# A change to a kernel

A Trainium2 kernel in Tile for eight cores. Each change is traced through the code before it is run; then its result is given, and at the end why.

## The inputs

From the reference program:

~~~python
kernel_name = 'mk_macaron_d1_jaxref_r8_542a7a'
_drawn_inputs = setup_float32
def setup_float32(seed: int=0):
    np.random.seed(seed)
    _w = jnp.asarray
    def _L0_attn_setup():
        import jax, jax.numpy as jnp
        import numpy as np
        B, L, D, H = (4, 128, 128, 16)
        HD = D // H
        MAX_LEN = 128
        SCALE = HD ** 0.5
        def _rel_idx(seq_len):
            r = jnp.arange(seq_len)
            dist = r[None, :] - r[:, None]
            return jnp.clip(dist, -MAX_LEN, MAX_LEN) + MAX_LEN
        key = jax.random.key(0)
        ks = jax.random.split(key, 7)
        sd = 1.0 / np.sqrt(D)
        x = jax.random.normal(ks[0], (B, L, D), dtype=jnp.float32)
        Wq = jax.random.normal(ks[1], (D, D), dtype=jnp.float32) * sd
        Wk = jax.random.normal(ks[2], (D, D), dtype=jnp.float32) * sd
        Wv = jax.random.normal(ks[3], (D, D), dtype=jnp.float32) * sd
        Wo = jax.random.normal(ks[4], (D, D), dtype=jnp.float32) * sd
        pek = jax.random.normal(ks[5], (2 * MAX_LEN + 1, HD), dtype=jnp.float32) / np.sqrt(HD)
        pev = jax.random.normal(ks[6], (2 * MAX_LEN + 1, HD), dtype=jnp.float32) / np.sqrt(HD)
        return {'x': x, 'Wq': Wq, 'Wk': Wk, 'Wv': Wv, 'Wo': Wo, 'pek': pek, 'pev': pev}
    _L0_attn_in = _L0_attn_setup()
    def _L0_ffn_setup():
        import jax, jax.numpy as jnp
        import numpy as np
        B, S, D = (4, 512, 128)
        DD = 4 * D
        N_EXPERTS = 8
        CAPACITY = 1.0
        LN_EPS = 1e-05
        key = jax.random.key(0)
        ks = jax.random.split(key, 8)
        s1 = 1.0 / np.sqrt(D)
        s2 = 1.0 / np.sqrt(DD)
        return {'x': jax.random.normal(ks[0], (B, S, D), jnp.float32), 'gate_w': jax.random.normal(ks[1], (N_EXPERTS, D), jnp.float32) * 0.02, 'ln_w': jnp.ones((D,), jnp.float32), 'ln_b': jnp.zeros((D,), jnp.float32), 'fc1s': jax.random.normal(ks[2], (N_EXPERTS, DD, D), jnp.float32) * s1, 'b1s': jax.random.normal(ks[3], (N_EXPERTS, DD), jnp.float32) * s1, 'fc2s': jax.random.normal(ks[4], (N_EXPERTS, D, DD), jnp.float32) * s2, 'b2s': jax.random.normal(ks[5], (N_EXPERTS, D), jnp.float32) * s2}
    _L0_ffn_in = _L0_ffn_setup()
    _d = {'L0_attn_x': _L0_attn_in['x'], 'L0_attn_Wq': _L0_attn_in['Wq'], 'L0_attn_Wk': _L0_attn_in['Wk'], 'L0_attn_Wv': _L0_attn_in['Wv'], 'L0_attn_Wo': _L0_attn_in['Wo'], 'L0_attn_pek': _L0_attn_in['pek'], 'L0_attn_pev': _L0_attn_in['pev'], 'L0_ffn_gate_w': _L0_ffn_in['gate_w'], 'L0_ffn_ln_w': _L0_ffn_in['ln_w'], 'L0_ffn_ln_b': _L0_ffn_in['ln_b'], 'L0_ffn_fc1s': _L0_ffn_in['fc1s'], 'L0_ffn_b1s': _L0_ffn_in['b1s'], 'L0_ffn_fc2s': _L0_ffn_in['fc2s'], 'L0_ffn_b2s': _L0_ffn_in['b2s']}
    _x0 = _d['L0_attn_x']
    _d['L0_attn_x'] = jax.random.normal(jax.random.fold_in(jax.random.key(0), 1), (16, 256, 128), dtype=_x0.dtype)
    del _x0
    return _d
def setup_float32(seed=0):
    import zlib
    import numpy as np
    out = dict(_drawn_inputs(seed))
    spreads = {'L0_ffn_ln_w': (1.0, 0.6), 'L0_ffn_ln_b': (0.0, 0.8)}
    factors = {'L0_ffn_b1s': 8.0, 'L0_ffn_b2s': 8.0}
    for name, (base, spread) in spreads.items():
        noise = np.random.default_rng([zlib.crc32(name.encode()), seed]).standard_normal(out[name].shape)
        drawn = base * np.exp(spread * noise) if base else spread * noise
        out[name] = jnp.asarray(drawn.astype(out[name].dtype))
    for name, factor in factors.items():
        out[name] = (out[name] * factor).astype(out[name].dtype)
    return out
def setup_inputs():
    return {k: jnp.asarray(v).astype(jnp.bfloat16) for k, v in setup_float32(0).items()}
~~~

## The kernel

This version passes the check below. Parts that the changes do not touch are left out, as marked.

~~~python
import numpy as np
import concourse.bass as bass
from concourse import mybir
F32 = mybir.dt.float32
F16 = mybir.dt.float16
BF = mybir.dt.bfloat16
ACT = mybir.ActivationFunctionType
ALU = mybir.AluOpType
AX = mybir.AxisListType
GROUPS = [list(range(8))]
EPS = 1e-5
ROUNDS = 6
WAYS = 17
STAGE = 3
# ... lines 15 to 23 left out
def bcast(ap, dim, n):
    return ap.unsqueeze(dim).broadcast_to(list(ap.shape[:dim]) + [n] + list(ap.shape[dim:]))
def setup(k):
    nc, tc, cst, stg, ps, ins = k.nc, k.tc, k.cst, k.stg, k.ps, k.ins
    k.x_sb = cst.tile([128, 4, 128], BF, name="x_sb")
    fc1n = stg.tile([128, 4, 128], BF, name="fc1n")
    fc2n = stg.tile([128, 512], BF, name="fc2n")
    gln = stg.tile([10, 128], BF, name="gln")
    b1n = stg.tile([8, 512], BF, name="b1n")
    b2n = stg.tile([8, 128], BF, name="b2n")
    wn = {n: stg.tile([128, 128], BF, name="n" + n) for n in ("Wq", "Wk", "Wv", "Wo")}
    ekn = stg.tile([128, 3, 2, 64], BF, name="ekn")
    pvn = stg.tile([128, 2048], BF, name="pvn")
# ... lines 37 to 44 left out
    for n in ("Wq", "Wk", "Wv", "Wo"):
        nc.sync.dma_start(out=wn[n][:], in_=ins["L0_attn_" + n][:, :])
    tab = nc.dram_tensor("pe_tab", [2, 391, 8], BF)
    for t, n in enumerate(("L0_attn_pek", "L0_attn_pev")):
# ... lines 49 to 51 left out
    k.idb = cst.tile([128, 128], BF, name="idb")
    nc.gpsimd.memset(k.idb[:], 0.0)
    nc.gpsimd.affine_select(k.idb[:], k.idb[:], pattern=[[-1, 128]], compare_op=ALU.not_equal, fill=1.0, base=0, channel_multiplier=1)
    k.idf = cst.tile([128, 128], F32, name="idf")
    nc.gpsimd.memset(k.idf[:], 0.0)
    nc.gpsimd.affine_select(k.idf[:], k.idf[:], pattern=[[-1, 128]], compare_op=ALU.not_equal, fill=1.0, base=0, channel_multiplier=1)
    k.blk = cst.tile([128, 128], F32, name="blk")
    nc.gpsimd.memset(k.blk[:], 1.0)
    bv = k.blk[:].rearrange("p (j s) -> p j s", s=8)
    nc.gpsimd.affine_select(bv, bv, pattern=[[-8, 16], [0, 8]], compare_op=ALU.is_ge, fill=0.0, base=0, channel_multiplier=1)
    nc.gpsimd.affine_select(bv, bv, pattern=[[8, 16], [0, 8]], compare_op=ALU.is_ge, fill=0.0, base=7, channel_multiplier=-1)
    hm = k.blk[:].rearrange("p (h s) -> p h s", s=8)[:, :, 0]
    k.hmr = stg.tile([128, 16], F32, name="hmr")
    nc.gpsimd.memset(k.hmr[:], 1.0)
    nc.gpsimd.affine_select(k.hmr[:], k.hmr[:], pattern=[[8, 16]], compare_op=ALU.is_ge, fill=0.0, base=-120, channel_multiplier=1)
    nc.gpsimd.affine_select(k.hmr[:], k.hmr[:], pattern=[[-8, 16]], compare_op=ALU.is_ge, fill=0.0, base=127, channel_multiplier=-1)
    jint = stg.tile([128, 1], mybir.dt.int32, name="jint")
    nc.gpsimd.iota(jint[:], pattern=[[0, 1]], base=8, channel_multiplier=1)
    k.mhalf = cst.tile([128, 8], F32, name="mhalf")
    nc.vector.memset(k.mhalf[:], -0.5)
    ones = stg.tile([128, 128], BF, name="ones")
    nc.vector.memset(ones[:], 1.0)
    k.ones1 = cst.tile([1, 128], F32, name="ones1")
    nc.vector.memset(k.ones1[:], 1.0)
# ... lines 76 to 89 stand in the diff
    gl = cst.tile([128, 10], F32, name="gl")
    k.gwB = cst.tile([128, 8], BF, name="gwB")
    k.gsum = cst.tile([128, 8], F32, name="gsum")
    k.gwT, k.lnT = gl[:, 0:8], gl[:, 8:10]
    def gate_consts():
        tg = ps.tile([128, 10], BF, name="tg", tag="sm")
        nc.tensor.transpose(tg[:], gln[:], k.idb[0:10, 0:10])
        nc.vector.tensor_copy(k.gwB[:], tg[:, 0:8])
        nc.vector.tensor_copy(gl[:], tg[:])
        gs = ps.tile([128, 8], F32, name="gs", tag="sm")
        nc.tensor.matmul(gs[:], lhsT=ones[:], rhs=k.gwB[:], start=True, stop=True)
        nc.vector.tensor_copy(k.gsum[:], gs[:])
    k.gate_consts = gate_consts
    def send1():
        cc, s1 = k.cc, k.sems.pop(0)
        i1 = cc.remote_dma_broadcast_einops(k.W1[:], w1[:], remote_sem=s1, repeat="R p f -> S p R f")
# ... lines 106 to 112 stand in the diff
        nc.scalar.copy(w2[:], t2[:].rearrange("p a f -> p (a f)"))
        cc, s2 = k.cc, k.sems.pop(0)
        i2 = cc.remote_dma_broadcast_einops(k.W2[:], w2[:], remote_sem=s2, repeat="R p f -> S p R f")
        cc.wait_inc(s2, i2, acquire=[k.W2[:]])
    k.send2 = send2
    def tables():
        k.sel = cst.tile([8, 128], F32, name="sel")
        nc.vector.tensor_copy(k.sel[:].rearrange("r (j s) -> r j s", s=8), bcast(k.idf[0:8, 0:8], 1, 16))
        k.b16 = cst.tile([128, 16], F16, name="b16")
        nc.vector.tensor_copy(k.b16[:], hm)
        nc.vector.tensor_scalar(jint[:], jint[:], 3, None, op0=ALU.logical_shift_right)
        jf = stg.tile([128, 1], F32, name="jf")
        nc.vector.tensor_copy(jf[:], jint[:])
        k.jst = cst.tile([128, ROUNDS], F32, name="jst")
        for r in range(ROUNDS):
            nc.vector.tensor_scalar(k.jst[:, r:r + 1], jf[:], float(WAYS) ** -(r + 1), None, op0=ALU.mult)
# ... lines 129 to 135 stand in the diff
        nc.vector.tensor_copy(k.b1T[:], tb1[:])
    k.biases = biases
    def tps(dst, src, rows, cols, tag="sm"):
        t = ps.tile([cols, rows], BF, name="tp", tag=tag)
        nc.tensor.transpose(t[:], src, k.idb[0:rows, 0:rows])
        nc.vector.tensor_copy(dst, t[:])
    def consts_a():
        im = stg.tile([32, 4], F32, name="im")
        nc.vector.tensor_reduce(im[:], k.idf[0:32, 0:32].rearrange("p (e i) -> p i e", i=4), axis=AX.X, op=ALU.max)
        b2p = ps.tile([32, 128], F32, name="b2p", tag="sm")
        rep = stg.tile([8, 32], BF, name="rep")
        nc.vector.tensor_copy(rep[:].rearrange("p (e i) -> p e i", i=4), bcast(k.idf[0:8, 0:8], 2, 4))
# ... lines 148 to 157 stand in the diff
        nc.vector.tensor_reduce(mr[:], k.hmr[:].rearrange("p (c m) -> p m c", m=8), axis=AX.X, op=ALU.max)
        k.mrev = cst.tile([128, 64], F32, name="mrev")
        nc.vector.tensor_copy(k.mrev[:].rearrange("p (q r) -> p q r", r=8), bcast(mr[:], 1, 8))
        k.bm = cst.tile([128, 2], F32, name="bm")
        nc.vector.tensor_reduce(k.bm[:], hm.rearrange("p (r b s) -> p b r s", b=2, s=2), axis=AX.XY, op=ALU.max)
        rbm = stg.tile([128, 8], F32, name="rbm")
        nc.vector.tensor_reduce(rbm[:], hm.rearrange("p (c s) -> p c s", s=2), axis=AX.X, op=ALU.max)
        hs = stg.tile([128, 16], F32, name="hs")
# ... lines 166 to 177 stand in the diff
            nc.sync.dma_start(out=ekn[:, :, c, :], in_=bass.AP(tensor=ta.tensor, offset=ta.offset, ap=[[8, 128], [1024, 3], [1, 64]]))
        nc.sync.dma_start(out=pvn[:], in_=bass.AP(tensor=ta.tensor, offset=ta.offset + 391 * 8 + 56, ap=[[8, 128], [1, 2048]]))
        k.PVS = cst.tile([128, 64, 33], BF, name="PVS")
# ... lines 181 to 191 stand in the diff
        t = ps.tile([128, 3, 128], BF, name="tek", tag="sm")
        for t_ in range(3):
# ... lines 194 to 212 stand in the diff
        k.nc.tensor.matmul(t[:], lhsT=k.idb[:], rhs=k.xT0[:].rearrange("p i t -> p (i t)"), start=True, stop=True, skip_group_check=True)
def stats(k, x, two):
    nc, wk = k.nc, k.wk
    st = wk.tile([128, 4, 6], F32, name="bst", tag="bst")
    mv = wk.tile([128, 4, 2], F32, name="bmv", tag="bmv")
    for i in range(4):
        nc.vector.bn_stats(st[:, i, :], x[:, i, :])
    for i in range(4):
        nc.vector.bn_aggr(mv[:, i, :], st[:, i, :])
    ve = wk.tile([128, 2, 4], F32, name="ve", tag="ve")
    nc.vector.tensor_scalar(ve[:, 0], mv[:, :, 1], EPS, None, op0=ALU.add)
    n = 1
    if two:
        nc.vector.scalar_tensor_tensor(ve[:, 1], ve[:, 0], EPS, mv[:, :, 1], op0=ALU.mult, op1=ALU.add)
        n = 2
    rs = wk.tile([128, 2, 4], F32, name="rs", tag="rs")
    for a in reversed(range(n)):
        nc.gpsimd.tensor_tensor(rs[:, a], ve[:, a], k.mhalf[:, 0:4], op=ALU.pow)
    return mv, rs
# ... lines 232 to 237 stand in the diff
    lg = ps.tile([128, 4, 8], F32, name="lg", tag="sm")
# ... lines 239 to 253 stand in the diff
        else:
# ... lines 255 to 268 stand in the diff
    sm = wk.tile([128, 4], F32, name="sm_", tag="sm_")
    nc.vector.tensor_reduce(sm[:], ex[:], axis=AX.X, op=ALU.add)
# ... lines 271 to 296 stand in the diff
    ljs = wk.tile([128, ROUNDS], F32, name="ljs", tag="ljs")
    w = wk.tile([128, 8, 4], F32, name="w", tag="w")
    wT = wk.tile([32, 128], BF, name="wT", tag="wT")
    def compare(r):
        jk = wk.tile([128, 512], BF, name="jk", tag="jk")
        nc.vector.tensor_scalar(jk[:], sr[:], th[:, r:r + 1], None, op0=ALU.is_ge, op1=ALU.add, accum_out=cn[:, r:r + 1])
        if r + 1 < ROUNDS:
            nc.vector.tensor_tensor(ljs[:, r:r + 1], lo[:, r:r + 1], k.jst[:, r + 1:r + 2], op=ALU.add)
    def spread():
        srp = ps.tile([128, 512], F32, name="srp", tag="sm")
        nc.tensor.matmul(srp[:], lhsT=k.sel[:], rhs=rcv[:], start=True, stop=True)
        nc.vector.tensor_copy(sr[:], srp[:])
        compare(0)
    def count(r):
        step = float(WAYS) ** -(r + 1)
        c = ps.tile([128, 16], F32, name="c", tag="sm")
        nc.tensor.matmul(c[:], lhsT=cn[:, r:r + 1].broadcast_to([128, 128]), rhs=k.b16[:], start=True, stop=True)
        ge = wk.tile([128, 16], F32, name="ge", tag="ge")
        nc.vector.tensor_scalar(ge[:], c[:], 511.5, None, op0=ALU.is_ge, op1=ALU.add, accum_out=n[:, r:r + 1])
        if r + 1 < ROUNDS:
            nc.vector.tensor_scalar(th[:, r + 1:r + 2], n[:, r:r + 1], step, ljs[:, r:r + 1], op0=ALU.mult, op1=ALU.add)
        nc.vector.tensor_scalar(lo[:, r + 1:r + 2], n[:, r:r + 1], step, lo[:, r:r + 1], op0=ALU.mult, op1=ALU.add)
        if r + 1 < ROUNDS:
            compare(r + 1)
        else:
            inc = cc.remote_dma_broadcast_einops(tr[:], lo[0:1, ROUNDS:ROUNDS + 1], remote_sem=st, repeat="R p c -> S p (R c)")
            cc.wait_inc(st, inc, acquire=[tr[:]])
    def weigh():
        tb = ps.tile([128, 8], F32, name="tb", tag="sm")
        nc.tensor.matmul(tb[:], lhsT=k.ones1[:], rhs=tr[:], start=True, stop=True)
        nc.vector.tensor_tensor(w[:], p[:], bcast(tb[:], 2, 4), op=ALU.is_ge)
        nc.vector.tensor_tensor(w[:], w[:], p[:], op=ALU.mult)
    def weigh_t():
        wTp = ps.tile([32, 128], F32, name="wTp", tag="sm")
        nc.tensor.transpose(wTp[:], w[:].rearrange("p e i -> p (e i)"), k.idf[:])
        nc.vector.tensor_copy(wT[:], wTp[:])
    oe = wk.tile([128, 8, 4, 128], BF, name="oe", tag="oe")
    os = wk.tile([128, 8, 4, 128], BF, name="os", tag="os")
    wb = [bcast(w[:, e, :], 2, 128) for e in range(8)]
    hs, hT, o = {}, {}, {}
    def up(u):
        e, f = u // 2, u % 2
        hs[u] = h = ps.tile([128, 2, 512], F32, name="h", tag="big")
        for j in range(2):
            a = 2 * f + j
            nc.tensor.matmul(h[:, j, :], lhsT=k.W1[:, e, 128 * a:128 * a + 128], rhs=yT[:], start=True, stop=True)
    def gelu(u):
        e, f = u // 2, u % 2
        if f == 0:
            hT[e] = wk.tile([128, 4, 512], BF, name="hT", tag="hT", bufs=3)
        for j in range(2):
            a = 2 * f + j
# ... lines 349 to 358 stand in the diff
                nc.tensor.matmul(o[e][:, i, :], lhsT=hT[e][:, a, i * 128:(i + 1) * 128], rhs=k.W2[:, e, 128 * a:128 * a + 128],
                                 start=(a == 0 and i == 0), stop=(a == 3), skip_group_check=True)
# ... lines 361 to 384 stand in the diff
        if u % 2 and e < 6:
            nc.vector.tensor_copy(oe[:, e], o[e])
        if u == 13:
            nc.vector.tensor_tensor(os[:, 6], o[6], wb[6], op=ALU.mult)
            for e in range(4):
                (nc.gpsimd if e < 2 else nc.vector).tensor_tensor(os[:, e], oe[:, e], wb[e], op=ALU.mult)
    for e in (4, 5):
        for i in range(4):
            nc.scalar.activation(os[:, e, i], oe[:, e, i], ACT.Copy, scale=w[:, e, i:i + 1])
    if first:
        nc.scalar.activation(k.warm[:], hT[7][0:1, 3, 0:1], ACT.Exp)
    acc = ps.tile([128, 512], F32, name="acc", tag="sm")
# ... lines 397 to 406 stand in the diff
def attention(k, x, x2T):
    nc, wk, ps = k.nc, k.wk, k.ps
    mv, rs = stats(k, x, False)
    x1p = ps.tile([128, 4, 128], F32, name="x1p", tag="sm")
# ... lines 411 to 417 stand in the diff
    xb = wk.tile([128, 4, 128], BF, name="xb", tag="yn")
    for i in range(4):
        if i % 2 == 0:
# ... lines 421 to 430 stand in the diff
    nc.scalar.copy(xTv[:, 1:4:2], tpx[:, 1:4:2])
    xh = xT[:].rearrange("d (b f q) -> d f b q", b=2, f=2)
    qp = ps.tile([128, 2, 256], F32, name="qp", tag="sm")
# ... lines 434 to 453 stand in the diff
        if eng == "v":
            nc.vector.tensor_scalar(QH[:, f, h], src, k.mcol[:, h:h + 1], None, op0=ALU.mult)
        else:
            nc.scalar.activation(QH[:, f, h], src, ACT.Copy, scale=k.mcol[:, h:h + 1])
# ... lines 458 to 473 stand in the diff
    for half in range(2):
        for kt in range(half + 1):
            P[half, kt] = wk.tile([128, 128, 32], BF, name="P%d%d" % (half, kt), tag="P", bufs=3)
    units = [(u, kt, t) for u in range(4) for kt in reversed(range(u // 2 + 1)) for t in range(2)]
    Ss = {}
    def scores(n):
        u, kt, t = units[n]
        q0 = 64 * u + 32 * t
        Ss[n] = S = ps.tile([128, 2, 512], F32, name="S", tag="big")
        Sc = S[:].rearrange("p c (q b h) -> p c b q h", b=2, h=8)
        for b in range(2):
            for c in range(2):
                nc.tensor.matmul(Sc[:, c, b], lhsT=KTv[64 * c:64 * c + 64, kt, b],
                                 rhs=QH[64 * c:64 * c + 64, u // 2, :, b, q0 % 128:q0 % 128 + 32].rearrange("p h q -> p q h"),
                                 start=(b == 0), stop=False, skip_group_check=True, tile_position=(64 * c, 0))
        for j in range(4):
            q = q0 + 8 * j
            w0 = 128 * kt - q + 255
            for c in range(2):
                nc.tensor.matmul(S[:, c, 128 * j:128 * j + 128], lhsT=k.EK[64 * c:64 * c + 64, w0:w0 + 128],
                                 rhs=QX[64 * c:64 * c + 64, q:q + 8].rearrange("p q b h -> p (q b h)"), start=False, stop=True,
                                 skip_group_check=True, tile_position=(64 * c, 0))
    def exps(n):
        u, kt, t = units[n]
        half = u // 2
        qh = 64 * (u % 2) + 32 * t
        Pt = P[half, kt][:, qh:qh + 32, :]
        nc.scalar.activation(Pt.rearrange("p q (b c h) -> p c (q b) h", b=2, c=2), Ss[n][:].rearrange("p c (x h) -> p c x h", h=8), ACT.Exp, scale=float(8.0 ** -0.5))
# ... lines 502 to 539 stand in the diff
            for r in range(4):
                for t in range(2):
                    nc.tensor.matmul(rc[:, b, :, r], lhsT=k.SelZ[:, 2 * r + b].rearrange("p h d -> p (h d)"), rhs=rh[:, t, 32 * half:32 * half + 32],
                                     start=(t == 0), stop=(t == 1), skip_group_check=True)
        rcs = wk.tile([128, 2, 128], F32, name="rcs", tag="rcs", bufs=2)
        (nc.vector.tensor_copy if half == 0 else nc.scalar.copy)(rcs[:], rc[:].rearrange("p b q r -> p b (q r)"))
        nc.vector.tensor_tensor(OT[:, :, 128 * half:128 * half + 128], O[half][:], rcs[:], op=ALU.mult)
# ... lines 547 to 553 stand in the diff
            nc.vector.tensor_copy(V4[:, :, :, h, 8 * h:8 * h + 8], vv[:, :, :, h, :])
    def heads1():
        nc.vector.tensor_copy(QT[:, 1], qp[:, 1])
        nc.vector.tensor_copy(KT[:, 1], kp[:, 1])
        for h in range(8):
            head(1, h, "v")
    after = {
# ... lines 561 to 570 stand in the diff
    for f in after[1]:
# ... lines 572 to 595 stand in the diff
        for i in range(2 * rp, 2 * rp + 2):
            nc.tensor.transpose(xo[:, i, :], x2T[:, i, :], k.idf[:])
    return xo
def kernel(tc, ins, outs):
    nc = tc.nc
    k = Ctx()
    k.nc, k.tc, k.ins = nc, tc, ins
    with (
        tc.tile_pool(name="cst", bufs=1) as cst,
        tc.tile_pool(name="stg", bufs=1) as stg,
        tc.tile_pool(name="wk", bufs=1) as wk,
        tc.tile_pool(name="ps", bufs=2, space=bass.MemoryType.PSUM) as ps,
    ):
        k.cst, k.stg, k.wk, k.ps = cst, stg, wk, ps
        k.W1 = cst.tile([128, 8, 512], BF, name="W1")
        k.W2 = cst.tile([128, 8, 512], BF, name="W2")
        k.rcv = [cst.tile([8, 512], F32, name="rcv%d" % t) for t in range(2)]
        k.tr = [cst.tile([1, 8], F32, name="tr%d" % t) for t in range(2)]
        every = [cst.tile([128, 8, 256], BF, name="every%d" % t) for t in range(2)]
        x1 = cst.tile([128, 4, 128], F32, name="x1")
        x2 = cst.tile([128, 4, 128], F32, name="x2")
        x2T = cst.tile([128, 4, 128], F32, name="x2T")
        x3 = cst.tile([128, 4, 128], BF, name="x3")
        k.QH = cst.tile([128, 4096], BF, name="QH")
        outsb = [k.W1[:], k.W2[:], every[0][:], every[1][:]] + [t[:] for t in k.rcv + k.tr]
# ... lines 621 to 628 stand in the diff
            setup(k)
# ... lines 630 to 636 stand in the diff
                nc.vector.tensor_copy(x3[:], (x1 if STAGE == 1 else x2)[:])
            sf = k.sems[-2:]
            for t in range(2):
                inc = cc.remote_dma_broadcast_einops(every[t][:], x3[:, 2 * t:2 * t + 2].rearrange("p t d -> p (t d)"), remote_sem=sf[t], repeat="R p f -> S p R f")
                cc.wait_inc(sf[t], inc, acquire=[every[t][:]])
        oa = outs[0][:, :, :]
        for t in range(2):
            of = bass.AP(tensor=oa.tensor, offset=oa.offset + 256 * t, ap=[[512, 128], [65536, 8], [1, 256]])
            for q in range(2):
                (nc.sync if q % 2 else nc.scalar).dma_start(out=of[:, 4 * q:4 * q + 4], in_=every[t][:, 4 * q:4 * q + 4])
~~~

## The check

Each version is built for the chip and then run in the instruction-level simulator with its race detector on. The run must end, and the outputs must be finite and agree with the reference within bounds. A version can fail by a data race, a semaphore race, a deadlock, NaN or inf, wrong values, a read of memory that it has not written, or a refusal by the build. The simulator fills memory that was never written with NaN and refuses most reads of bytes that still belong to an earlier tile. Tile gives a tile its slot at its first write; tiles of one tag take their slots in the order in which the code first writes them, while other ready work may be reordered; a deadlock over slots is found when the kernel is built.

## Change 1, to the kernel above

~~~diff
--- before.py
+++ after.py
@@ -76,14 +76,14 @@
     warm = stg.tile([1, 1], F32, name="warm")
     k.warm = warm
     nc.scalar.activation(warm[:], k.ones1[0:1, 0:1], ACT.Exp)
-    xTp = ps.tile([128, 4, 128], BF, name="xTp", tag="mid", bufs=1)
+    xTp = ps.tile([128, 4, 128], BF, name="xTp", tag="mid")
     for i in range(4):
         nc.tensor.transpose(xTp[:, i, :], k.x_sb[:, i, :], k.idb[:])
     k.xT0 = cst.tile([128, 4, 128], BF, name="xT0")
     nc.scalar.copy(k.xT0[:], xTp[:])
     w1 = stg.tile([128, 512], BF, name="w1")
     w2 = stg.tile([128, 512], BF, name="w2")
-    t1 = ps.tile([128, 4, 128], BF, name="t1", tag="mid", bufs=1)
+    t1 = ps.tile([128, 4, 128], BF, name="t1", tag="mid")
     for a in range(4):
         nc.tensor.transpose(t1[:, a, :], fc1n[:, a, :], k.idb[:])
     nc.scalar.copy(w1[:], t1[:].rearrange("p a f -> p (a f)"))
@@ -106,7 +106,7 @@
         cc.wait_inc(s1, i1, acquire=[k.W1[:]])
     k.send1 = send1
     def send2():
-        t2 = ps.tile([128, 4, 128], BF, name="t2", tag="mid", bufs=1)
+        t2 = ps.tile([128, 4, 128], BF, name="t2", tag="mid")
         f2 = fc2n[:].rearrange("d (p a) -> d a p", a=4)
         for a in range(4):
             nc.tensor.transpose(t2[:, a, :], f2[:, a, :], k.idb[:])
@@ -129,7 +129,7 @@
     k.tables = tables
     def biases():
         k.b1T = cst.tile([128, 4, 8], F32, name="b1T")
-        tb1 = ps.tile([128, 4, 8], BF, name="tb1", tag="mid", bufs=1)
+        tb1 = ps.tile([128, 4, 8], BF, name="tb1", tag="mid")
         b1v = b1n[:].rearrange("e (p a) -> e a p", a=4)
         for a in range(4):
             nc.tensor.transpose(tb1[:, a, :], b1v[:, a, :], k.idb[0:8, 0:8])
@@ -148,10 +148,16 @@
         nc.tensor.matmul(b2p[:], lhsT=rep[:], rhs=b2n[:], start=True, stop=True)
         k.b2x = cst.tile([32, 4, 128], BF, name="b2x")
         nc.vector.tensor_tensor(k.b2x[:], bcast(b2p[:], 1, 4), bcast(im[:], 2, 128), op=ALU.mult)
-        for n in ("Wq", "Wk", "Wv"):
-            t = cst.tile([128, 128], BF, name=n + "T")
-            setattr(k, n + "T", t)
-            tps(t[:], wn[n][:], 128, 128)
+    k.consts_a = consts_a
+    def qkvo():
+        k.WT = cst.tile([128, 4, 128], BF, name="WT")
+        t = ps.tile([128, 4, 128], BF, name="tw", tag="sm")
+        for j, n in enumerate(("Wq", "Wk", "Wv", "Wo")):
+            nc.tensor.transpose(t[:, j, :], wn[n][:], k.idb[:])
+        nc.scalar.copy(k.WT[:], t[:])
+        k.WqT, k.WkT, k.WvT, k.WoT = [k.WT[:, j, :] for j in range(4)]
+    k.qkvo = qkvo
+    def consts_m():
         k.mcol = cst.tile([128, 8], F32, name="mcol")
         nc.vector.tensor_reduce(k.mcol[:], hm.rearrange("p (c m) -> p m c", m=8), axis=AX.X, op=ALU.max)
         mr = stg.tile([128, 8], F32, name="mr")
@@ -166,12 +172,15 @@
         nc.vector.tensor_reduce(hs[:], k.idf[:].rearrange("p (c h) -> p h c", h=16), axis=AX.X, op=ALU.max)
         k.SelZ = cst.tile([128, 8, 16, 8], BF, name="SelZ")
         k.WqR = cst.tile([128, 16, 8, 8], BF, name="WqR")
-        nc.gpsimd.tensor_copy(k.WqR[:], bcast(k.WqT[:].rearrange("p (h d) -> p h d", d=8), 2, 8))
+        nc.gpsimd.tensor_copy(k.WqR[:], bcast(k.WqT.rearrange("p (h d) -> p h d", d=8), 2, 8))
         hsb = stg.tile([128, 16, 8], BF, name="hsb")
         nc.gpsimd.tensor_copy(hsb[:], bcast(hs[:], 2, 8))
+        k.hsb, k.rbm = hsb, rbm
+    k.consts_m = consts_m
+    def consts_z():
         for c in range(8):
-            nc.vector.tensor_scalar(k.SelZ[:, c], hsb[:], rbm[:, c:c + 1], None, op0=ALU.mult)
-    k.consts_a = consts_a
+            nc.vector.tensor_scalar(k.SelZ[:, c], k.hsb[:], k.rbm[:, c:c + 1], None, op0=ALU.mult)
+    k.consts_z = consts_z
     def consts_b(after):
         nc.vector.tensor_copy(pvn[0:1, 0:1], after)
         for c in range(2):
@@ -181,11 +190,11 @@
         nc.gpsimd.memset(k.PVS[:, :, 32:33], 1.0)
         k.V1 = cst.tile([128, 4, 16, 32], BF, name="V1")
         nc.gpsimd.memset(k.V1[:], 0.0)
+        k.wor = stg.tile([128, 8, 8, 16], BF, name="wor")
+        nc.gpsimd.tensor_copy(k.wor[:], bcast(wn["Wo"][:].rearrange("o (h d) -> o d h", d=8), 2, 8))
     k.consts_b = consts_b
     def consts_p():
         nc.gpsimd.tensor_copy(k.PVS[:, :, 0:32], pvn[:].rearrange("p (c m) -> p c m", m=32))
-        k.wor = stg.tile([128, 8, 8, 16], BF, name="wor")
-        nc.gpsimd.tensor_copy(k.wor[:], bcast(wn["Wo"][:].rearrange("o (h d) -> o d h", d=8), 2, 8))
     k.consts_p = consts_p
     def consts_c():
         k.EK = cst.tile([128, 384], BF, name="EK")
@@ -194,19 +203,14 @@
             nc.tensor.transpose(t[:, t_, :], ekn[:, t_].rearrange("p c d -> p (c d)"), k.idb[:])
         nc.vector.tensor_copy(k.EK[:], t[:].rearrange("p t c -> p (t c)"))
     k.consts_c = consts_c
-    def consts_d():
-        k.WoT = cst.tile([128, 128], BF, name="WoT")
-        t = ps.tile([128, 128], BF, name="two", tag="mid", bufs=1)
-        nc.tensor.transpose(t[:], wn["Wo"][:], k.idb[:])
-        nc.scalar.copy(k.WoT[:], t[:])
-        k.WoZ = cst.tile([128, 2, 8, 128], BF, name="WoZ")
-        for dq in range(2):
-            t = ps.tile([128, 4, 128], BF, name="tz", tag="mid", bufs=1)
-            for j in range(4):
-                nc.tensor.transpose(t[:, j, :], k.wor[:, 4 * dq + j].rearrange("o c h -> o (c h)"), k.idb[:])
-            for b in range(2):
-                nc.scalar.activation(k.WoZ[:, b, 4 * dq:4 * dq + 4, :], t[:], ACT.Copy, scale=k.bm[:, b:b + 1])
+    k.WoZ = cst.tile([128, 8, 128], BF, name="WoZ")
+    def consts_d(dq=0):
+        t = ps.tile([128, 4, 128], BF, name="tz", tag="sm")
+        for j in range(4):
+            nc.tensor.transpose(t[:, j, :], k.wor[:, 4 * dq + j].rearrange("o c h -> o (c h)"), k.idb[:])
+        nc.vector.tensor_copy(k.WoZ[:, 4 * dq:4 * dq + 4, :], t[:])
     k.consts_d = consts_d
+    k.consts_e = lambda: consts_d(1)
 def warm(k, n):
     t = k.ps.tile([128, 512], F32, name="warm", tag="big")
     for _ in range(n):
@@ -232,6 +236,8 @@
 def ffn(k, x, xs, xT, xout, first):
     nc, tc, wk, ps = k.nc, k.tc, k.wk, k.ps
     mv, rs = stats(k, xs, True)
+    if not first:
+        k.nc.scalar.copy(x[:], xs[:])
     if first:
         k.send1()
         k.gate_consts()
@@ -239,15 +245,21 @@
     for i in range(4):
         nc.tensor.matmul(lg[:, i, :], lhsT=xT[:, i, :], rhs=k.gwB[:] if first else k.gwT, start=True, stop=True)
     mg = wk.tile([128, 4, 8], F32, name="mg", tag="mg")
-    warm(k, 3)
+    warm(k, 3 if first else 6)
     nc.vector.tensor_tensor(mg[:], bcast(mv[:, :, 0], 2, 8), bcast(k.gsum[:], 1, 4), op=ALU.mult)
+    nc.vector.tensor_tensor(mg[:], lg[:], mg[:], op=ALU.subtract)
+    mx = wk.tile([128, 4], F32, name="mx", tag="mx")
+    nc.vector.tensor_reduce(mx[:], mg[:], axis=AX.X, op=ALU.max)
+    ex = wk.tile([128, 4, 8], F32, name="ex", tag="ex")
+    nc.vector.tensor_tensor(ex[:], mg[:], bcast(mx[:], 2, 8), op=ALU.subtract)
     if first:
+        k.biases()
         k.send2()
         k.tables()
     ab = wk.tile([128, 3, 4], F32, name="ab", tag="ab")
     nc.vector.scalar_tensor_tensor(ab[:, 2], mv[:, :, 0], -1.0, rs[:, 1], op0=ALU.mult, op1=ALU.mult)
     yn = wk.tile([128, 4, 128], BF, name="yn", tag="yn")
-    tpy = ps.tile([128, 512], BF, name="tpy", tag="mid", bufs=1)
+    tpy = ps.tile([128, 512], BF, name="tpy", tag="mid")
     for i in range(4):
         if i % 2 == 0:
             nc.vector.tensor_scalar(yn[:, i, :], x[:, i, :], mv[:, i, 0:1], rs[:, 1, i:i + 1], op0=ALU.subtract, op1=ALU.mult)
@@ -255,14 +267,10 @@
             nc.scalar.activation(yn[:, i, :], x[:, i, :], ACT.Identity, scale=rs[:, 1, i:i + 1], bias=ab[:, 2, i:i + 1])
     for i in (0, 2, 1, 3):
         nc.tensor.transpose(tpy[:, i * 128:(i + 1) * 128], yn[:, i, :], k.idb[:])
-    warm(k, 3)
-    nc.vector.tensor_tensor(mg[:], lg[:], mg[:], op=ALU.subtract)
-    mx = wk.tile([128, 4], F32, name="mx", tag="mx")
-    nc.vector.tensor_reduce(mx[:], mg[:], axis=AX.X, op=ALU.max)
-    ex = wk.tile([128, 4, 8], F32, name="ex", tag="ex")
-    nc.vector.tensor_tensor(ex[:], mg[:], bcast(mx[:], 2, 8), op=ALU.subtract)
     nc.vector.tensor_tensor(ex[:], ex[:], bcast(rs[:, 0], 2, 8), op=ALU.mult)
     nc.scalar.activation(ex[:], ex[:], ACT.Exp)
+    if first:
+        k.qkvo()
     nc.scalar.activation(k.warm[:], k.ones1[0:1, 0:1], ACT.Gelu_apprx_tanh)
     yT = wk.tile([128, 512], BF, name="yT", tag="yT")
     nc.vector.tensor_scalar(yT[:], tpy[:], k.lnT[:, 0:1], k.lnT[:, 1:2], op0=ALU.mult, op1=ALU.add)
@@ -271,26 +279,6 @@
     nc.vector.reciprocal(sm[:], sm[:])
     p = wk.tile([128, 8, 4], F32, name="p", tag="p")
     nc.vector.tensor_tensor(p[:], ex[:].rearrange("p i e -> p e i"), bcast(sm[:], 1, 8), op=ALU.mult)
-    pTp = ps.tile([32, 128], F32, name="pTp", tag="sm")
-    nc.tensor.transpose(pTp[:], p[:].rearrange("p e i -> p (e i)"), k.idf[:])
-    pT = wk.tile([32, 128], F32, name="pT", tag="pT")
-    nc.vector.tensor_copy(pT[:], pTp[:])
-    rcv, tr = k.rcv.pop(0), k.tr.pop(0)
-    cc, sa, st = k.cc, k.sems.pop(0), k.sems.pop(0)
-    inc = cc.remote_dma_broadcast_einops(rcv[:], pT[:], remote_sem=sa, rearrange="R (S a) t -> S R (a t)", sizes={"a": 4})
-    cc.wait_inc(sa, inc, acquire=[rcv[:]])
-    nc.vector.tensor_scalar(ab[:, 0], rs[:, 0], 0.5, 1.0, op0=ALU.mult, op1=ALU.add)
-    nc.vector.scalar_tensor_tensor(ab[:, 1], mv[:, :, 0], -0.5, rs[:, 0], op0=ALU.mult, op1=ALU.mult)
-    lo = wk.tile([128, ROUNDS + 1], F32, name="lo", tag="lo")
-    th = wk.tile([128, ROUNDS + 1], F32, name="th", tag="th")
-    nc.vector.memset(lo[:, 0:1], 0.0)
-    nc.vector.tensor_copy(th[:, 0:1], k.jst[:, 0:1])
-    base = wk.tile([128, 4, 128], F32, name="base", tag="base")
-    for i in range(4):
-        nc.gpsimd.tensor_scalar(base[:, i, :], x[:, i, :], ab[:, 0, i:i + 1], ab[:, 1, i:i + 1], op0=ALU.mult, op1=ALU.add)
-    if first:
-        k.biases()
-        k.consts_b(pT[0:1, 0:1])
     sr = wk.tile([128, 512], F32, name="sr", tag="sr")
     cn = wk.tile([128, ROUNDS], F16, name="cn", tag="cn")
     n = wk.tile([128, ROUNDS], F32, name="n", tag="n")
@@ -349,10 +337,8 @@
             nc.scalar.activation(hT[e][:, a, :], hs[u][:, j, :], ACT.Gelu_apprx_tanh, bias=k.b1T[:, a, e:e + 1])
     def down(u):
         e, f = u // 2, u % 2
-        if u == 0:
-            o["t"] = ps.tile([128, 2, 4, 128], F32, name="o", tag="mid", bufs=1)
         if f == 0:
-            o[e] = o["t"][:, e % 2]
+            o[e] = ps.tile([128, 4, 128], F32, name="o", tag="mid")[:]
         for j in range(2):
             a = 2 * f + j
             for i in range(4):
@@ -361,24 +347,40 @@
     acc = None
     at = k.slots[0 if first else 1]
     up(0)
+    pTp = ps.tile([32, 128], F32, name="pTp", tag="sm")
+    nc.tensor.transpose(pTp[:], p[:].rearrange("p e i -> p (e i)"), k.idf[:])
+    pT = wk.tile([32, 128], F32, name="pT", tag="pT")
+    nc.vector.tensor_copy(pT[:], pTp[:])
+    rcv, tr = k.rcv.pop(0), k.tr.pop(0)
+    cc, sa, st = k.cc, k.sems.pop(0), k.sems.pop(0)
+    inc = cc.remote_dma_broadcast_einops(rcv[:], pT[:], remote_sem=sa, rearrange="R (S a) t -> S R (a t)", sizes={"a": 4})
+    cc.wait_inc(sa, inc, acquire=[rcv[:]])
+    nc.vector.tensor_scalar(ab[:, 0], rs[:, 0], 0.5, 1.0, op0=ALU.mult, op1=ALU.add)
+    nc.vector.scalar_tensor_tensor(ab[:, 1], mv[:, :, 0], -0.5, rs[:, 0], op0=ALU.mult, op1=ALU.mult)
+    lo = wk.tile([128, ROUNDS + 1], F32, name="lo", tag="lo")
+    th = wk.tile([128, ROUNDS + 1], F32, name="th", tag="th")
+    nc.vector.memset(lo[:, 0:1], 0.0)
+    nc.vector.tensor_copy(th[:, 0:1], k.jst[:, 0:1])
+    base = wk.tile([128, 4, 128], F32, name="base", tag="base")
+    for i in range(4):
+        nc.gpsimd.tensor_scalar(base[:, i, :], x[:, i, :], ab[:, 0, i:i + 1], ab[:, 1, i:i + 1], op0=ALU.mult, op1=ALU.add)
+    if first:
+        k.consts_b(pT[0:1, 0:1])
     up(1)
-    spread()
     for u in range(16):
         gelu(u)
         if u + 2 < 16:
             up(u + 2)
         for ev in at.get(u, ()):
-            if ev == "w":
+            if ev == "s":
+                spread()
+            elif ev == "w":
                 weigh()
             elif ev == "t":
                 weigh_t()
-            elif ev == "a" and first:
-                k.consts_a()
-            elif ev == "p" and first:
-                k.consts_p()
-            elif ev == "c" and first:
-                k.consts_c()
-            elif isinstance(ev, int):
+            elif isinstance(ev, str):
+                getattr(k, "consts_" + ev)()
+            else:
                 count(ev)
         down(u)
         e = u // 2
@@ -397,10 +399,9 @@
     nc.tensor.matmul(acc[:], lhsT=wT[:], rhs=k.b2x[:].rearrange("p i d -> p (i d)"), start=True, stop=False, skip_group_check=True)
     for e in (6, 0, 2, 4, 3, 1, 5):
         nc.tensor.matmul(acc[:], lhsT=k.idb[:], rhs=os[:, e].rearrange("p i d -> p (i d)"), start=False, stop=False, skip_group_check=True)
-    nc.vector.tensor_tensor(os[:, 7], o[7], wb[7], op=ALU.mult)
-    nc.tensor.matmul(acc[:], lhsT=k.idb[:], rhs=os[:, 7].rearrange("p i d -> p (i d)"), start=False, stop=True, skip_group_check=True)
-    if first:
-        k.consts_d()
+    for t in range(2):
+        nc.vector.tensor_tensor(os[:, 7, 2 * t:2 * t + 2], o[7][:, 2 * t:2 * t + 2], wb[7][:, 2 * t:2 * t + 2], op=ALU.mult)
+        nc.tensor.matmul(acc[:, 256 * t:256 * t + 256], lhsT=k.idb[:], rhs=os[:, 7, 2 * t:2 * t + 2].rearrange("p i d -> p (i d)"), start=False, stop=True, skip_group_check=True)
     av = acc[:].rearrange("p (i d) -> p i d", i=4)
     for t in range(2):
         nc.vector.scalar_tensor_tensor(xout[:, 2 * t:2 * t + 2], av[:, 2 * t:2 * t + 2], 0.5, base[:, 2 * t:2 * t + 2], op0=ALU.mult, op1=ALU.add)
@@ -411,7 +412,6 @@
     for i in range(4):
         nc.tensor.transpose(x1p[:, i, :], x[:, i, :], k.idf[:])
     x1T = wk.tile([128, 4, 128], F32, name="x1T", tag="x1T")
-    nc.scalar.copy(x1T[:], x1p[:])
     warm(k, 6)
     nb = wk.tile([128, 4], F32, name="nb", tag="nb")
     nc.vector.scalar_tensor_tensor(nb[:], mv[:, :, 0], -1.0, rs[:, 0], op0=ALU.mult, op1=ALU.mult)
@@ -421,10 +421,10 @@
             nc.vector.tensor_scalar(xb[:, i, :], x[:, i, :], mv[:, i, 0:1], rs[:, 0, i:i + 1], op0=ALU.subtract, op1=ALU.mult)
         else:
             nc.scalar.activation(xb[:, i, :], x[:, i, :], ACT.Identity, scale=rs[:, 0, i:i + 1], bias=nb[:, i:i + 1])
+    nc.scalar.copy(x1T[:], x1p[:])
     tpx = ps.tile([128, 4, 128], BF, name="tpa", tag="sm")
     for i in (0, 2, 1, 3):
         nc.tensor.transpose(tpx[:, i, :], xb[:, i, :], k.idb[:])
-    warm(k, 3)
     xT = wk.tile([128, 512], BF, name="xT", tag="yT")
     xTv = xT[:].rearrange("d (c r) -> d r c", r=4)
     nc.vector.tensor_copy(xTv[:, 0:4:2], tpx[:, 0:4:2])
@@ -434,20 +434,24 @@
     QT = wk.tile([128, 2, 256], BF, name="QT", tag="QT")
     KT = wk.tile([128, 2, 256], BF, name="KT", tag="KT")
     for f in range(2):
-        nc.tensor.matmul(qp[:, f, :], lhsT=k.WqT[:], rhs=xh[:, f], start=True, stop=True)
+        nc.tensor.matmul(qp[:, f, :], lhsT=k.WqT, rhs=xh[:, f], start=True, stop=True)
     nc.scalar.copy(QT[:, 0], qp[:, 0])
     QX = wk.tile([128, 256, 2, 8], BF, name="QX", tag="QX")
     xu = xT[:].rearrange("d (b u q) -> d u q b", b=2, u=4)
     gq = {}
     def qx_mm(u):
-        gq[u] = ps.tile([128, 8, 64, 2], F32, name="gq", tag="big" if u == 0 else "mid", bufs=2 if u == 0 else 1)
+        if u == 0:
+            t = ps.tile([128, 8, 64, 2], F32, name="gq", tag="big")
+            gq[u] = [t[:, 0:4], t[:, 4:8]]
+        else:
+            gq[u] = [ps.tile([128, 4, 64, 2], F32, name="gq", tag="mid")[:] for _ in range(2)]
         for h in range(8):
             for c in range(2):
-                nc.tensor.matmul(gq[u][64 * c:64 * c + 64, h], lhsT=k.WqR[:, 8 * c + h].rearrange("p r d -> p (r d)"), rhs=xu[:, u],
+                nc.tensor.matmul(gq[u][h // 4][64 * c:64 * c + 64, h % 4], lhsT=k.WqR[:, 8 * c + h].rearrange("p r d -> p (r d)"), rhs=xu[:, u],
                                  start=True, stop=True, skip_group_check=True, tile_position=(0, 64 * c))
     def qx(u, hh):
         dst = QX[:, 64 * u:64 * u + 64, :, 4 * hh:4 * hh + 4].rearrange("p q b h -> p h q b")
-        nc.vector.tensor_tensor(dst, gq[u][:, 4 * hh:4 * hh + 4], bcast(bcast(k.mrev[:], 1, 4), 3, 2), op=ALU.mult)
+        nc.vector.tensor_tensor(dst, gq[u][hh], bcast(bcast(k.mrev[:], 1, 4), 3, 2), op=ALU.mult)
     QH = k.QH[:].rearrange("p (f h b q) -> p f h b q", f=2, h=8, b=2)
     def head(f, h, eng):
         src = QT[:, f].rearrange("p (b q) -> p b q", b=2)
@@ -458,16 +462,16 @@
     qx_mm(0)
     kp = ps.tile([128, 2, 256], F32, name="kp", tag="sm")
     for f in range(2):
-        nc.tensor.matmul(kp[:, f, :], lhsT=k.WkT[:], rhs=xh[:, f], start=True, stop=True)
+        nc.tensor.matmul(kp[:, f, :], lhsT=k.WkT, rhs=xh[:, f], start=True, stop=True)
     qx_mm(1)
     for h in range(4):
         head(0, h, "a")
     head(0, 4, "v")
     head(0, 5, "v")
+    head(0, 6, "v")
+    head(0, 7, "v")
     qx(0, 0)
     qx(0, 1)
-    head(0, 6, "v")
-    head(0, 7, "v")
     nc.scalar.copy(KT[:, 0], kp[:, 0])
     KTv = KT[:].rearrange("p f (b q) -> p f b q", b=2)
     P = {}
@@ -502,38 +506,44 @@
         if kt == half:
             nc.gpsimd.affine_select(Pt, Pt, pattern=[[1, 32], [0, 32]], compare_op=ALU.is_ge, fill=0.0, base=qh, channel_multiplier=-1)
     OT = wk.tile([128, 2, 256], BF, name="OT", tag="OT")
-    Rl = wk.tile([128, 8, 64], BF, name="Rl", tag="Rl")
+    Rl = wk.tile([128, 8, 2, 64], BF, name="Rl", tag="Rl")
+    rrm = wk.tile([128, 2, 64], F32, name="rrm", tag="rrm")
     rr = wk.tile([128, 64], F32, name="rr", tag="rr")
     rh = wk.tile([128, 2, 64], BF, name="rh", tag="rh")
     R, O, rcs = {}, {}, {}
-    def relv(u):
+    def relv(u, a, kts=None):
         half = u // 2
-        R[u] = ps.tile([128, 2, 512], F32, name="R", tag="mid", bufs=1)
-        for j in range(16):
-            q4 = 16 * u + j
+        kts = range(half, -1, -1) if kts is None else kts
+        if (u, a) not in R:
+            R[u, a] = ps.tile([128, 8, 33], F32, name="R", tag="mid")
+        for j in range(8):
+            q4 = 16 * u + 8 * a + j
             q1 = q4 % 32
-            for kt in range(half + 1):
-                nc.tensor.matmul(R[u][:, j // 8, 33 * (j % 8):33 * (j % 8) + 33], lhsT=P[half, kt][:, 4 * q1:4 * q1 + 4, :].rearrange("p r c -> p (r c)"),
-                                 rhs=k.PVS[:, 63 - q4 + 32 * kt, :], start=(kt == 0), stop=(kt == half), skip_group_check=True)
+            for kt in kts:
+                nc.tensor.matmul(R[u, a][:, j, :], lhsT=P[half, kt][:, 4 * q1:4 * q1 + 4, :].rearrange("p r c -> p (r c)"),
+                                 rhs=k.PVS[:, 63 - q4 + 32 * kt, :], start=(j == 0 and kt == half), stop=(kt == 0), skip_group_check=True)
     def relv_out(u):
-        Rv = R[u][:, :, 0:264].rearrange("p a (q m) -> p a q m", m=33)
         sl = slice(16 * u, 16 * u + 16)
-        rv = rr[:, sl].rearrange("p (a q) -> p a q", a=2)
-        nc.vector.reciprocal(rv, Rv[:, :, :, 32])
+        for a in range(2):
+            nc.vector.reciprocal(rr[:, 16 * u + 8 * a:16 * u + 8 * a + 8], R[u, a][:, :, 32])
         nc.vector.tensor_copy(rh[:, 0, sl], rr[:, sl])
         nc.vector.tensor_tensor(rh[:, 1, sl], rr[:, sl], rh[:, 0, sl], op=ALU.subtract)
-        for r in range(4):
-            pr = slice(32 * r, 32 * r + 32)
-            nc.vector.tensor_tensor(Rl[pr, :, sl].rearrange("p d (a q) -> p a q d", a=2), Rv[pr, :, :, 8 * (3 - r):8 * (3 - r) + 8],
-                                    bcast(rr[pr, sl].rearrange("p (a q) -> p a q", a=2), 3, 8), op=ALU.mult)
-    def content(half):
-        O[half] = ps.tile([128, 2, 128], F32, name="O", tag="sm")
-        for b in range(2):
-            for h in range(4):
-                for kt in range(half + 1):
+        nc.vector.tensor_tensor(rrm[:, :, sl], bcast(rr[:, sl], 1, 2), bcast(k.bm[:], 2, 16), op=ALU.mult)
+        for a in range(2):
+            s8 = slice(16 * u + 8 * a, 16 * u + 8 * a + 8)
+            for r in range(4):
+                pr = slice(32 * r, 32 * r + 32)
+                src = R[u, a][pr, :, 8 * (3 - r):8 * (3 - r) + 8].rearrange("p q m -> p m q")
+                nc.vector.tensor_tensor(Rl[pr, :, :, s8], bcast(src, 2, 2), bcast(rrm[pr, :, s8], 1, 8), op=ALU.mult)
+    def content(half, kts=None):
+        if half not in O:
+            O[half] = ps.tile([128, 2, 128], F32, name="O", tag="sm")
+        for kt in (range(half, -1, -1) if kts is None else kts):
+            for b in range(2):
+                for h in range(4):
                     for g in range(4):
                         nc.tensor.matmul(O[half][32 * g:32 * g + 32, b, :], lhsT=k.V1[:, 2 * b + kt, 4 * g + h, :], rhs=P[half, kt][:, :, 16 * b + 4 * g + h],
-                                         start=(h == 0 and kt == 0), stop=(h == 3 and kt == half), skip_group_check=True, tile_position=(0, 32 * g))
+                                         start=(b == 0 and h == 0 and kt == half), stop=(h == 3 and kt == 0), skip_group_check=True, tile_position=(0, 32 * g))
     def content_out(half):
         rc = ps.tile([128, 2, 32, 4], F32, name="rc", tag="sm")
         for b in range(2):
@@ -547,7 +557,7 @@
     def values():
         vp = ps.tile([128, 4, 128], F32, name="vp", tag="sm")
         for t in range(4):
-            nc.tensor.matmul(vp[:, t, :], lhsT=xT[:, 128 * t:128 * t + 128], rhs=k.WvT[:], start=True, stop=True)
+            nc.tensor.matmul(vp[:, t, :], lhsT=xT[:, 128 * t:128 * t + 128], rhs=k.WvT, start=True, stop=True)
         vv = vp[:].rearrange("p t (g h d) -> p t g h d", g=4, h=4)
         V4 = k.V1[:].rearrange("p t (g h) m -> p t g h m", h=4)
         for h in range(4):
@@ -561,10 +571,11 @@
         1: [lambda: qx(1, 0), lambda: qx(1, 1), lambda: qx_mm(2), heads1, lambda: qx(2, 0), lambda: qx(2, 1)],
         3: [values],
         4: [lambda: qx_mm(3), lambda: qx(3, 0), lambda: qx(3, 1)],
-        6: [lambda: relv(0), lambda: relv_out(0)],
-        7: [lambda: relv(1), lambda: relv_out(1)],
+        6: [lambda: relv(0, 0), lambda: relv(0, 1), lambda: relv_out(0)],
+        7: [lambda: relv(1, 0), lambda: relv(1, 1), lambda: relv_out(1)],
         8: [lambda: content(0), lambda: content_out(0)],
-        10: [lambda: relv(2), lambda: relv_out(2)],
+        10: [lambda: relv(2, 0), lambda: relv(2, 1), lambda: relv_out(2)],
+        11: [lambda: relv(3, 0, [1]), lambda: relv(3, 1, [1]), lambda: content(1, [1])],
     }
     scores(0)
     scores(1)
@@ -572,24 +583,25 @@
         f()
     for n in range(12):
         exps(n)
+        if n == 10:
+            relv(3, 0, [0])
         if n + 2 < 12:
             scores(n + 2)
             for f in after.get(n + 2, ()):
                 f()
-    relv(3)
+    relv(3, 1, [0])
     relv_out(3)
-    content(1)
+    content(1, [0])
     content_out(1)
     OTv = OT[:].rearrange("p b (q r) -> p r b q", r=4)
     ys = [ps.tile([128, 2, 512], F32, name="y", tag="big") for _ in range(2)]
     yv = [ys[r // 2][:, r % 2, 0:128] for r in range(4)]
     for r in range(4):
-        nc.tensor.matmul(yv[r].rearrange("p (b q) -> p b q", b=2), lhsT=k.WoT[:], rhs=OTv[:, r], start=True, stop=False, skip_group_check=True)
+        nc.tensor.matmul(yv[r].rearrange("p (b q) -> p b q", b=2), lhsT=k.WoT, rhs=OTv[:, r], start=True, stop=False, skip_group_check=True)
     for d in range(8):
-        for b in range(2):
-            for r in range(4):
-                nc.tensor.matmul(yv[r][:, 64 * b:64 * b + 64], lhsT=k.WoZ[32 * r:32 * r + 32, b, d, :], rhs=Rl[32 * r:32 * r + 32, d, :],
-                                 start=False, stop=(d == 7), skip_group_check=True, tile_position=(32 * r, 0))
+        for r in range(4):
+            nc.tensor.matmul(yv[r], lhsT=k.WoZ[32 * r:32 * r + 32, d, :], rhs=Rl[32 * r:32 * r + 32, d].rearrange("p b q -> p (b q)"),
+                             start=False, stop=(d == 7), skip_group_check=True, tile_position=(32 * r, 0))
     xo = ps.tile([128, 4, 128], F32, name="xo", tag="sm")
     for rp in range(2):
         nc.vector.tensor_tensor(x2T[:, 2 * rp:2 * rp + 2, :], ys[rp][:, :, 0:128], x1T[:, 2 * rp:2 * rp + 2, :], op=ALU.add)
@@ -621,8 +633,8 @@
         ET = mybir.EngineType
         four = {ET.Pool, ET.PE, ET.DVE, ET.Activation}
         k.slots = [
-            {1: ["a"], 3: [0], 5: [1], 6: [2, "p"], 8: [3, "c"], 9: [4], 11: [5], 13: ["w", "t"]},
-            {2: [0], 4: [1], 5: [2], 7: [3], 9: [4], 10: [5], 12: ["w", "t"]},
+            {0: ["s"], 1: ["d"], 2: ["m", "e"], 3: [0], 4: [1], 5: ["p"], 6: [2], 7: [3, "c"], 8: ["z"], 9: [4], 10: [5], 11: ["a"], 12: ["w", "t"]},
+            {0: ["s"], 3: [0], 4: [1], 6: [2], 7: [3], 9: [4], 10: [5], 12: ["w", "t"]},
         ]
         with tc.collective(replica_groups=GROUPS, shared_outs=outsb, sems=8) as cc, tc.manual_schedule(engines=four):
             k.cc, k.sems = cc, list(cc.sems)
@@ -630,7 +642,8 @@
             ffn(k, k.x_sb, k.x_sb, k.xT0, x1, True)
             if STAGE >= 2:
                 xo = attention(k, x1, x2T)
-                nc.scalar.copy(x2[:], xo[:])
+                if STAGE == 2:
+                    nc.scalar.copy(x2[:], xo[:])
             if STAGE >= 3:
                 ffn(k, x2, xo, x2T, x3, False)
             else:
~~~

### Trace

1. The hunks, in order.
- Setup: `xTp`, `t1`, `t2`, `tb1` drop `bufs=1`, so tag "mid" takes the pool's two slots.
- `consts_a` is split into `consts_a`, `qkvo`, `consts_m`, `consts_z`; the four weight transposes go to `k.WT` through `tw` (tag "sm").
- `k.wor` moves to `consts_b`; `consts_d` writes an unmasked `WoZ` of [128,8,128] half by half.
- `ffn`: `x2` is now copied inside it; `mg/mx/ex` and `biases` move up; the p exchange moves after `up(0)`; `spread` becomes event "s".
- `down`: one bank per `o[e]`. Tail: `os[:,7]` in halves.
- `attention`: `gq` for u = 1 to 3 in two one-bank tiles, `R` per (u, a), mask moved to `Rl`/`rrm`, `content` and `relv` split by kt.
- New slots; the `x2` copy in `kernel` is for STAGE 2 only.

2. PSUM total. "big" is [128,2,512] F32, 4096 bytes, 2 banks × 2 = 4. "sm" is at most 2048 bytes × 2 = 2 banks. "mid" is now `o`: 4·128·4 = 2048 bytes; `gq`: 4·64·2·4 = 2048; `R`: 8·33·4 = 1056; each one bank × 2 = 2. The sum is 8 banks, exactly PSUM.

3. Can the "mid" rotation block? First writes run xTp, t1, tb1, t2, tpy, o0 to o7. tb1 needs xTp, freed by `nc.scalar.copy(k.xT0[:], xTp[:])`; t2 needs t1, freed by the copy to `w1`; tpy needs tb1, freed by the copy to `b1T`. `o[e]` is first written at u = 2e and needs `o[e-2]`, copied out at u = 2e-3. For o7 (u = 14), o5 was copied at u = 11. o6 leaves at u = 13 with `wb[6]`, and "w" runs at u = 12. Every release precedes its successor.

4. "sm" in the first ffn: tg, gs, lg, tw, pTp, srp, tz, tz, c0 to c3, tek, c4, c5, b2p, tb, wTp, acc. `lg` is now read at once by the `mg` subtract, before `qkvo`. Each remaining tile is copied or reduced just after its PE writes. No tile is held across two later allocations.

5. New names against writers. `getattr(k, "consts_" + ev)` meets "d", "m", "e", "p", "c", "z", "a"; all seven attributes are assigned in `setup`, and "e" is `lambda: consts_d(1)`. At u = 1 "d" reads `k.wor`, written in `consts_b` before the loop. At u = 2 "m" reads `k.WqT`, set by `qkvo` after the Exp. "z" at 8 reads `k.hsb`, `k.rbm` from "m". "a" at 11 writes `b2x`, read after the loop. "p" at 5 reads `pvn`, loaded in `consts_b`. `ffn` number two's slots have only "s", integers, "w", "t", so no constant is rebuilt.

6. Could `spread`, `count` or `compare` meet unbound closure names? `rcv`, `tr`, `cc`, `st`, `lo`, `th` are now assigned after the definitions, but before event "s" at u = 0, the first call. Values hold too: `th[:, 0:1]` and `lo[:, 0:1]` are filled before the loop.

7. Semaphores. Pops: s1, s2, then sa, st, then sa, st in the second ffn: six of eight, and `sf = k.sems[-2:]` takes the last two. The order is unchanged. Does moving the p send behind `up(0)` make a cycle between cores? `up(0)` needs W1, whose send (`send1`) reads only local weights; the p send then needs local PE work; `spread` waits after the send. The chain has no back edge.

8. `x2`. In ffn two, `k.nc.scalar.copy(x[:], xs[:])` precedes the `yn` reads and the GpSimd `base` reads of x. `xs` is PSUM, read by `bn_stats` and ScalarE; Tile serializes same-bank pairs of engines, and GpSimd still sees only the SBUF copy.

9. `R` accumulation. The Trainium skill's PSUM page says a first matmul clears the bits of the whole bank for its quadrants, and a later one overwrites where the bit is clear. `start=(j == 0 and kt == half)`: for u = 0, j = 0 starts and j = 1 to 7 overwrite clear columns. For u = 2, j = 0: kt 1 starts, kt 0 adds; j = 1: kt 1 overwrites, kt 0 adds. For u = 3 all kt 1 matmuls come first, then kt 0 adds on set bits. Each `R[u, a]` owns its bank, and M = 4·32 = 128 reaches all quadrants.

10. `content`: `start=(b == 0 and h == 0 and kt == half)` for each g clears one quadrant. b = 0 fills columns 0–127; b = 1, h = 0 finds clear bits and overwrites 128–255; h 1–3 add; kt 0 adds. Correct for both halves.

11. Is P complete at each early read? Units 4,5 are u2 kt1; 6,7 u2 kt0; 8,9 u3 kt1; 10,11 u3 kt0. `after[11]` runs after `exps(9)`: P[1,1] is whole. `after[10]` follows `exps(8)`: units 4–7 are done. At n = 10, `relv(3, 0, [0])` has q1 = 16..23, rows 64–95, and unit 10 wrote qh = 64..95. `relv(3, 1, [0])` follows `exps(11)`. The R slots for u = 3 are freed by `relv_out(2)`; `xo` comes after the `OT` multiply, which frees O[1].

12. Mask algebra. Output partition is 32r + 16b + h; `bm` is one where (p // 16) % 2 == b. Formerly `WoZ` carried bm; now `rrm[:, b]` does, so the product over the 32 rows is the same. Shapes: `Rl[pr, :, :, s8]` is [32,8,2,8]; `bcast(src, 2, 2)` gives [32,8,2,8]; `bcast(rrm[pr, :, s8], 1, 8)` gives the same. One PSUM input only, three free dimensions, as `qx` also has. `yv[r]` has 128 columns in (b q), matching `Rl[..., d]` flattened; the four row tiles use four different banks.

13. `gq`: `gq[u][h // 4][64 * c:..., h % 4]` is [64,64,2], as `xu[:, u]`. `qx_mm(2)` needs both mid slots; `qx(1,0)` and `qx(1,1)` precede it. `qx(2,*)` precede `qx_mm(3)`, and `qx(3,*)` precede R[0].

14. Attention "sm": x1p, tpa, qp. qp needs x1p, whose ScalarE copy now sits behind the two `xb` activations; these wait only on stats and `nb`, so qp is reached. qp and kp are freed by `heads1` before `vp`.

15. Tail: the halves of `os[:, 7]` add into set bits of `acc` columns 256t to 256t+255; both precede the readers. SBUF growth is small: WoZ shrinks by 2048 bytes, Rl and rrm add 1536.

16. No fault was found. The riskiest new access is the split accumulation of `R[3, a]` and `O[1]` across units; `start=(j == 0 and kt == half)` with kt descending, and the unit order, close it. A remaining risk is the unprinted handling of `wait_inc` by the collective. The forecast is a pass.

Verdict before the run: it passes the check (chance of passing: 86 in 100).

### Result

The version passed the check.

## Why change 1 passed

A near version read memory that it had not written, or went out of bounds:

~~~text
concourse.bass_interp.WorkerFailure: Worker process crashed during simulation: 1 (exit code 1), 2 (exit code 1), 3 (exit code 1), 4 (exit code 1), 5 (exit code 1), 6 (exit code 1), 7 (exit code 1), 8 (exit code 1)
Worker 1 raised RuntimeError: Attempt to read data for sbuf tensor P10_808 (id: 125) accessed memory that's uninitialized
(The other workers' errors are in this exception's `raised`, and on stderr.)
~~~

From that version to this one:

~~~diff
--- before.py
+++ after.py
@@ -514,8 +514,7 @@
     def relv(u, a, kts=None):
         half = u // 2
-        kts = range(half + 1) if kts is None else kts
-        if kts[0] == 0 or half == 0 or (u, a) not in R:
-            if (u, a) not in R:
-                R[u, a] = ps.tile([128, 8, 33], F32, name="R", tag="mid")
+        kts = range(half, -1, -1) if kts is None else kts
+        if (u, a) not in R:
+            R[u, a] = ps.tile([128, 8, 33], F32, name="R", tag="mid")
         for j in range(8):
             q4 = 16 * u + 8 * a + j
@@ -523,5 +522,5 @@
             for kt in kts:
                 nc.tensor.matmul(R[u, a][:, j, :], lhsT=P[half, kt][:, 4 * q1:4 * q1 + 4, :].rearrange("p r c -> p (r c)"),
-                                 rhs=k.PVS[:, 63 - q4 + 32 * kt, :], start=(kt == half), stop=(kt == 0), skip_group_check=True)
+                                 rhs=k.PVS[:, 63 - q4 + 32 * kt, :], start=(j == 0 and kt == half), stop=(kt == 0), skip_group_check=True)
     def relv_out(u):
         sl = slice(16 * u, 16 * u + 16)
@@ -545,5 +544,5 @@
                     for g in range(4):
                         nc.tensor.matmul(O[half][32 * g:32 * g + 32, b, :], lhsT=k.V1[:, 2 * b + kt, 4 * g + h, :], rhs=P[half, kt][:, :, 16 * b + 4 * g + h],
-                                         start=(h == 0 and kt == half), stop=(h == 3 and kt == 0), skip_group_check=True, tile_position=(0, 32 * g))
+                                         start=(b == 0 and h == 0 and kt == half), stop=(h == 3 and kt == 0), skip_group_check=True, tile_position=(0, 32 * g))
     def content_out(half):
         rc = ps.tile([128, 2, 32, 4], F32, name="rc", tag="sm")
@@ -577,5 +576,5 @@
         8: [lambda: content(0), lambda: content_out(0)],
         10: [lambda: relv(2, 0), lambda: relv(2, 1), lambda: relv_out(2)],
-        11: [lambda: relv(3, 0, [1]), lambda: relv(3, 1, [1]), lambda: content(1, [1]), lambda: relv(3, 0, [0])],
+        11: [lambda: relv(3, 0, [1]), lambda: relv(3, 1, [1]), lambda: content(1, [1])],
     }
     scores(0)
@@ -585,4 +584,6 @@
     for n in range(12):
         exps(n)
+        if n == 10:
+            relv(3, 0, [0])
         if n + 2 < 12:
             scores(n + 2)
~~~

The fragile place is the early use of `P[1, 0]`. The code gives units 10 and 11 to u = 3, kt = 0; `exps(10)` first writes rows 64–95 and `exps(11)` rows 96–127. `relv(3, 0, [0])` takes `4 * q1` for q1 = 16 to 23, exactly rows 64–95. The passing version calls it under `if n == 10:`, directly after `exps(n)`, and calls `relv(3, 1, [0])` only after the loop.

The near version put `relv(3, 0, [0])` at the end of `after[11]`. That list runs in the trip n = 9, after `exps(9)` and `scores(11)` and before `exps(10)`. The matmul there read rows that nothing had yet written. The message names `P10_808`, the tile named "P%d%d" for half 1, kt 0, as uninitialized; it does not name the reader, but every other printed read of that tile comes after the `exps` that writes its rows, which leaves this `relv`. The rule comes from code and message: Tile orders a read only after writes traced before it.

The near version also set `start` for every j. By the PSUM page, a later j's start clears the bank's bits, so the postponed kt 0 matmuls would overwrite the kt 1 sums of every j but the last. `start=(j == 0 and kt == half)`, and the matching condition in `content`, prevent that; the failing run stopped before showing it, so this is not run.

On a chip. No chip run of this version is shown, and a pass in the simulator leaves that open.

The trace in hindsight. The forecast was right. Step 11 decided it: the recounted units place `exps(10)` on rows 64–95 of `P[1, 0]`, and `relv(3, 0, [0])` with q1 = 16 to 23 follows it. Steps 9 and 10 rightly close the split accumulation. Step 16 left the handling of `wait_inc` open because it is not printed; by default it only declares the coming count and holds no engine, and this core's later accesses to the acquired buffers wait, which agrees with step 7 finding no cycle.

To carry over. When a consumer is moved earlier into a software-pipelined loop, work out in which trip its list really runs and compare the rows it reads with the rows written by then. When an accumulation is split into passes over one PSUM bank, check that only its first matmul there, per quadrant written, sets `start`.
